# A change to a kernel

A Trainium2 kernel in raw Bass. Each change is traced through the code before it is run; then its result is given, and at the end why.

## The inputs

From the reference program:

~~~python
kernel_name = 'mk_audio_tower_d1_tok_audfeat512_r4_2a58a2'
~~~

The reference program's inputs, by name, type and shape:

~~~text
x: float32 [128, 750, 32]
L0_tok_W: float32 [512, 128]
L0_tok_b: float32 [128]
L0_attn_Wq: float32 [8, 128, 64]
L0_attn_Wk: float32 [8, 128, 64]
L0_attn_Wv: float32 [8, 128, 128]
L0_attn_Wlt: float32 [1024, 128]
L0_ffn_Wr: float32 [128, 8]
L0_ffn_br: float32 [8]
L0_ffn_W1: float32 [8, 128, 512]
L0_ffn_b1: float32 [8, 512]
L0_ffn_W2: float32 [8, 512, 128]
L0_ffn_b2: float32 [8, 128]
~~~

## The kernel

This version passes the check below. Parts that the changes do not touch are left out, as marked.

~~~python
from contextlib import ExitStack
import concourse.bass as bass
from concourse import mybir
ALU = mybir.AluOpType
ACT = mybir.ActivationFunctionType
F32 = mybir.dt.float32
F32R = mybir.dt.float32r
I32 = mybir.dt.int32
AX_X = mybir.AxisListType.X
P = 128
B, L, FEAT = 128, 750, 32
PATCH, STRIDE = 16, 8
S = (L - PATCH) // STRIDE + 1
D = 128
H, E = 8, 64
NE, FF = 8, 512
FC = FF // P
EPS = 1e-5
T = B * S
ROW = STRIDE * FEAT
NROW = S + 1
KC = ROW // P
GB = 4
NG = B // GB
GT = GB * S
HH = H // 2
UN = 2 * GB
WARM = 4
LAG_S, LAG_T, LAG_TK, LAG_M, LAG_V = 1, 2, 3, 4, 8
CT = 512
NCH = T // CT
RT = CT // P
NT = T // P
TURNS = 4
# ... lines 35 to 40 stand in the diff
ROOM = T + TT
TILES = 2 * T // TT + NE - 1
SPARE_ROW = NE * ROOM
SPARE = NE - 1
SORTED_ROWS = SPARE_ROW + SPARE * TT
CEIL = -(-SPARE * TR * ROWW // D)
Y_ROWS = 2 * T + (NE + SPARE) * TT
FIN = 8
FIRST = 4
OUTS = 4
MOST = T // TT
XRING = 6
WRING = 3
W1B = 2 * FF
WB = FC * 2 * D
SETUP = 9
REST = TILES - NE
TABLE_SET = 7
assert 2 * T % TT == 0 and T % CT == 0 and GT <= 512 and HH * S == GT and H * S * D == S * H * D
def at_least(eng, sem, value):
    if isinstance(value, int) and value <= 0:
        return
    eng.wait_ge(sem, value)
# ... lines 64 to 68 left out
def prepared(g, k):
    return UN * (g - 1) + k - 3 if isinstance(g, int) and g < WARM else -1
def exists(g):
    return not isinstance(g, int) or 0 <= g < NG
def build(nc, x, tok_w, tok_b, wq, wk, wv, wlt, wr, br, w1, b1, w2, b2, out):
    ax_dram = nc.dram_tensor("ax_scratch", (T * H * D,), F32, kind="Internal").ap()
    h_dram = nc.dram_tensor("h_scratch", (D, T), F32, kind="Internal").ap()
    sorted_dram = nc.dram_tensor("sorted_scratch", (SORTED_ROWS, ROWW), F32, kind="Internal").ap()
    y_dram = nc.dram_tensor("y_scratch", (Y_ROWS, D), F32, kind="Internal").ap()
    ax_in = ax_dram.rearrange("(b f h i) -> b f h i", f=D, h=H, i=S)
    ax_rows = ax_dram.rearrange("(t c) -> t c", c=H * D)
    x_rows = x.rearrange("b l f -> b (l f)")
    with ExitStack() as ctx, nc.allow_non_contiguous_dma("biases once"):
        def sb(name, shape, dt=F32, stack=ctx):
            return stack.enter_context(nc.sbuf_tensor(name, shape, dt))
        def sem(name):
            return ctx.enter_context(nc.semaphore(name))
        ident = sb("ident", [P, P])
# ... lines 87 to 93 stand in the diff
        osb = [outs[:, s] for s in range(OUTS)]
        wlt_h = sb("wlt_h", [P, AC, D], F32R)
        wlt_l = sb("wlt_l", [P, AC, D], F32R)
        wlt_f = sb("wlt_f", [P, AC - HL, D])
        w1s = sb("w1s", [D, NE, W1B], F32R)
        loading = ExitStack()
        w2room = sb("w2room", [P, NE, WB], stack=loading)
        loading.close()
        w2s = sb("w2s", [P, NE, WB], F32R)
# ... lines 103 to 109 stand in the diff
        power = sb("power", [P, GB])
        rank = sb("rank", [P, RT, NE])
        hidden = ExitStack()
        hid_h = sb("hid_h", [P, FC, TT], F32R, stack=hidden)
        hid_l = sb("hid_l", [P, FC, TT], F32R, stack=hidden)
        hidden.close()
        arow0 = sb("arow0", [P, RT, H * D])
        raw = arow0[:].rearrange("p r n -> p (r n)")
        hch0 = sb("hch0", [D, CT])
        first = ExitStack()
        tokw = sb("tokw", [P, 2 * KC, D], stack=first)
        tokb = sb("tokb", [D, 1], stack=first)
        pair_h = sb("pair_h", [D, H, D], F32R, stack=first)
        pair_l = sb("pair_l", [D, H, D], F32R, stack=first)
        wv_h = sb("wv_h", [D, H, D], F32R, stack=first)
        wv_l = sb("wv_l", [D, H, D], F32R, stack=first)
        w1last_b = sb("w1last_b", [P, NE // 2 * FF], stack=first)
        xin = sb("xin", [NROW, 2, GB, ROW], stack=first)
# ... lines 128 to 154 left out
        val = sb("val", [D, 2, GB, HH, S], stack=first)
        w1last_a = w2room[:].rearrange("p e n -> p (e n)")[:, 2 * H * GT:2 * H * GT + NE // 2 * FF]
        w1last = (w1last_a, w1last_b[:])
        wv_raw = val[:].rearrange("d a b h i -> d (a b h i)")[:, 0:H * D].rearrange("d (h f) -> d h f", h=H)
        first.close()
        h1tok = sb("h1tok", [P, NT, D])
        padi = sb("padi", [1, NE], I32)
        whosei = sb("whosei", [1, TILES], I32)
        wherei = sb("wherei", [1, TILES], I32)
        ready = sb("ready", [1, 2], I32)
        fillers = sb("fillers", [1, 2])
        real = sb("real", [1, 2], I32)
        second = ExitStack()
        arow = [arow0, sb("arow1", [P, RT, H * D], stack=second)]
        hch = [hch0, sb("hch1", [D, CT], stack=second)]
        aT_h = sb("aT_h", [P, TURNS, CT], F32R, stack=second)
        aT_l = sb("aT_l", [P, TURNS, CT], F32R, stack=second)
        aT_f = sb("aT_f", [P, AC - HL, CT], stack=second)
# ... lines 173 to 179 stand in the diff
        lg = sb("lg", [P, RT, NE], stack=second)
        eq = sb("eq", [P, RT, NE], stack=second)
        key = sb("key", [P, RT, NE], stack=second)
        one = sb("one", [P, 2, RT, NE], stack=second)
        mask_line = sb("mask_line", [P, 2 * RT, NE], F32R, stack=second)
        mask = mask_line[:, RT - 1:2 * RT - 1]
        upto = sb("upto", [P, RT, NE], F32R, stack=second)
        place = sb("place", [P, RT, NE], stack=second)
        top = sb("top", [P, 8, RT], stack=second)
        base = sb("base", [P, NE], stack=second)
        seat = sb("seat", [P, 2, RT, NE], stack=second)
        posf = sb("posf", [P, 2, RT], stack=second)
        posi = sb("posi", [P, 2, 2, RT], I32, stack=second)
        trow = sb("trow", [P, 2, 2, RT, ROWW], stack=second)
        blank = sb("blank", [P, 2, TR, ROWW], stack=second)
        spare_rows = h1tok[:, NT - CEIL:NT].rearrange("p n d -> p (n d)")[:, 0:SPARE * TR * ROWW].rearrange(
            "p (k r w) -> p k r w", k=SPARE, r=TR)
        ebase = sb("ebase", [P, NE], stack=second)
# ... lines 198 to 204 left out
        jump = sb("jump", [1, NE], stack=second)
        tile_no = sb("tile_no", [1, REST], stack=second)
        past = sb("past", [1, REST, NE], stack=second)
        jumps = sb("jumps", [1, REST, NE], stack=second)
        ahead = sb("ahead", [1, REST], stack=second)
        second.close()
        third = ExitStack()
        tin = sb("tin", [P, XRING, TR, ROWW], stack=third)
        w1t = sb("w1t", [D, 2, W1B], F32R, stack=third)
        w2t = sb("w2t", [P, WRING, WB], F32R, stack=third)
        x_h = sb("x_h", [D, 2, TT], F32R, stack=third)
        x_l = sb("x_l", [D, 2, TT], F32R, stack=third)
        yT = sb("yT", [D, 2, TT], stack=third)
        ytok = sb("ytok", [P, 2, TR, D], stack=third)
        third.close()
        fourth = ExitStack()
        yroom = sb("yroom", [P, FIN - FIRST, 2, RT, D], stack=fourth)
        sb("tile_room", [P, 8240], stack=fourth)
# ... lines 223 to 234 stand in the diff
        ws_2 = [sem(f"ws_2_{e}") for e in range(NE)]
        cs = sem("cs")
        qkT_done, qkT_kept, pair_done, pair_kept = (sem(n) for n in ("qkT_done", "qkT_kept", "pair_done", "pair_kept"))
        split_v, split_lt, high_kept, low_kept, split_c = (sem(n) for n in (
            "split_v", "split_lt", "high_kept", "low_kept", "split_c"))
        ws_b1, ws_last, w1_based, ws_b2 = (sem(n) for n in ("ws_b1", "ws_last", "w1_based", "ws_b2"))
        x_in = [sem("x_in0"), sem("x_in1")]
        xT_done, xT_kept, h_done, h_kept, h_out = (sem(n) for n in ("xT_done", "xT_kept", "h_done", "h_kept", "h_out"))
        htok_done, sixes_kept, moments_kept, var_kept, xcent_kept, rstd_kept, xtok_kept = (sem(n) for n in (
            "htok_done", "sixes_kept", "moments_kept", "var_kept", "xcent_kept", "rstd_kept", "xtok_kept"))
        xnT_kept, xnh_kept, xnl_kept, xn_done, xtokh_kept, xtokl_kept = (sem(n) for n in (
            "xnT_kept", "xnh_kept", "xnl_kept", "xn_done", "xtokh_kept", "xtokl_kept"))
        z_done, z_kept = sem("z_done"), sem("z_kept")
        score_done, peak_kept, cent_kept, exp_kept, total_kept, inv_kept = (sem(n) for n in (
            "score_done", "peak_kept", "cent_kept", "exp_kept", "total_kept", "inv_kept"))
        prob_kept, probT_done, probTh_kept, probTl_kept = (sem(n) for n in (
            "prob_kept", "probT_done", "probTh_kept", "probTl_kept"))
        mix_done, mixh_kept, mixl_kept, val_done, val_kept = (sem(n) for n in (
            "mix_done", "mixh_kept", "mixl_kept", "val_done", "val_kept"))
        val_out = [sem("val_out0"), sem("val_out1")]
        a_in = [sem("a_in0"), sem("a_in1")]
        aT_done, aTh_kept, aTl_kept, proj_done, h1_kept = (sem(n) for n in (
# ... lines 257 to 264 stand in the diff
        passed, padi_kept, table_set, ready_kept, blanks_in = (sem(n) for n in (
            "passed", "padi_kept", "table_set", "ready_kept", "blanks_in"))
        pads_set = sem("pads_set")
        table, pads_in, spares_in = (sem(n) for n in ("table", "pads_in", "spares_in"))
        tile_in = [sem(f"tile_in{i}") for i in range(XRING)]
        w1_in = [sem("w1_in0"), sem("w1_in1")]
        w2_in = [sem(f"w2_in{i}") for i in range(WRING)]
        xt_done, xh_kept, xl_kept = (sem(n) for n in ("xt_done", "xh_kept", "xl_kept"))
        hid_done, hidh_kept, hidl_kept, part_done = (sem(n) for n in ("hid_done", "hidh_kept", "hidl_kept", "part_done"))
        yT_kept, yt_done, ytok_kept = (sem(n) for n in ("yT_kept", "yt_done", "ytok_kept"))
        y_out = [sem("y_out0"), sem("y_out1")]
        y_in = [sem(f"y_in{i}") for i in range(FIN)]
        sum1_kept, sum2_kept, real_kept = sem("sum1_kept"), sem("sum2_kept"), sem("real_kept")
        out_sent = [sem(f"out_sent{i}") for i in range(OUTS)]
        Z_FIRST = {6: 9, 7: 11}
        Z_MID = {2: 5, 3: 7, 5: 8}
        Z_THEN = {1: 4, 2: 6, 6: 10}
        NR = 20
        block = ctx.enter_context(nc.Block())
        mm = nc.tensor.matmul
        def three(dst, wh, wl, vh, vl, start, stop):
            mm(dst, wh, vh, start=start, stop=False)
            mm(dst, wh, vl, start=False, stop=False)
            return mm(dst, wl, vh, start=False, stop=stop)
# ... lines 289 to 345 left out
                eng.wait_ge(val_out[half], 16 * NG)
        @block.sync
        def _(sp):
            def load_x(g, i, q):
                at_least(sp, xT_done, KC * (g - 1))
                if isinstance(g, int):
                    src = x_rows[g * GB:(g + 1) * GB, 0:NROW * ROW]
                else:
                    src = x_rows[bass.ds(g * GB, GB), 0:NROW * ROW]
                sp.dma_start(xin[:, q], src.rearrange("b (r c) -> r b c", c=ROW)).then_inc(x_in[q], 16)
            def store_h(g):
                at_least(sp, h_kept, g + 1)
                dst = h_dram[:, g * GT:(g + 1) * GT] if isinstance(g, int) else h_dram[:, bass.ds(g * GT, GT)]
                sp.dma_start(dst, hT[:]).then_inc(h_out, 16)
            def load_a(c, i, q):
                at_least(sp, aT_done, AC * (c - 1))
                at_least(sp, h1_kept, c - 1)
                if isinstance(c, int):
# ... lines 364 to 370 stand in the diff
            sp.wait_ge(x_in[0], 16)
            load_x(1, 0, 1)
            sp.dma_start(wv_raw, wv.rearrange("h d f -> d h f")).then_inc(ws_v, 16)
            store_h(0)
            def step(g, k, i, q):
                nxt = g + 1
                if k == 0 and exists(g + 2):
                    load_x(g + 2, i + 1, q)
                if k == 3 and exists(nxt):
                    store_h(nxt)
                if isinstance(g, int) and g == WARM - 1 and k == 5:
                    sp.wait_ge(pads_set, 2)
                    for e in range(NE):
                        sp.dma_start(sorted_dram[e * ROOM:e * ROOM + TT, :].rearrange("(p r) w -> p r w", p=P),
                                     pad_rows[:]).then_inc(blanks_in, 16)
                if isinstance(g, int) and g == NG - 1 and k == 0:
                    sp.wait_ge(low_kept, NE)
                    for half in (0, 1):
# ... lines 389 to 391 left out
                if h % HH == HH - 1 and exists(gv):
                    half = h // HH
                    at_least(sp, val_kept, H * gv + h + 1)
                    dst = ax_in[gv * GB:(gv + 1) * GB] if isinstance(gv, int) else ax_in[bass.ds(gv * GB, GB)]
                    sp.dma_start(dst[:, :, half * HH:(half + 1) * HH, :].rearrange("b f h i -> f b (h i)"),
# ... lines 397 to 424 left out
            def load_tile(n, i, q):
                if isinstance(n, int) and n < NE:
                    rows = sorted_dram[n * ROOM:n * ROOM + TT, :]
                else:
                    row = sp.value_load(wherei[0:1, bass.ds(n, 1)], min_val=0, max_val=SORTED_ROWS - TT)
                    rows = sorted_dram[bass.ds(row, TT), :]
                at_least(sp, y_out[q % 2], 16 * TR * (XRING // 2 * (i - 1) + q // 2 + 1))
                sp.dma_start(tin[:, q], rows.rearrange("(p r) w -> p r w", p=P)).then_inc(tile_in[q], 16)
            sp.wait_ge(proj_done, AC * NCH)
            sp.wait_ge(h1_kept, NCH - 1)
# ... lines 435 to 470 left out
            def rows(ap, c, first):
                sl = slice(first + c * CT, first + (c + 1) * CT) if isinstance(c, int) else bass.ds(c * CT + first, CT)
                return ap[sl, :].rearrange("(p r) d -> p r d", p=P)
            def load_y(c, i, q):
# ... lines 475 to 478 left out
                for choice in (0, 1):
                    sp.dma_start(yin[q][:, choice], rows(y_dram, c, (1 - choice) * T)).then_inc(y_in[q], 16)
# ... lines 481 to 483 left out
        def _(pool):
# ... lines 485 to 489 left out
            const(pool.memset(ident[:], 0.0))
# ... lines 491 to 494 left out
            const(pool.memset(before[:], 1.0))
            pool.wait_ge(cs, count[0])
            const(pool.affine_select(out=ident[:], in_=ident[:], compare_op=ALU.not_equal, fill=1.0, base=0,
# ... lines 498 to 500 left out
            const(pool.affine_select(out=before[:], in_=before[:], compare_op=ALU.is_gt, fill=0.0, base=0,
# ... lines 502 to 508 left out
            def scale_prob(g, k):
# ... lines 510 to 513 left out
                nc.gpsimd.tensor_tensor(prob[:, k % 2], expo[:, k % 2],
                                        inv[:, k % 2].unsqueeze(2).to_broadcast([S, HH, S]), ALU.mult).then_inc(prob_kept, 1)
# ... lines 516 to 519 left out
            def scale_xtok(g):
# ... lines 521 to 524 left out
                nc.gpsimd.tensor_tensor(xtok[:], xcent[:], rstdA[:].unsqueeze(2).to_broadcast([S, GB, D]),
                                        ALU.mult).then_inc(xtok_kept, 1)
# ... lines 527 to 591 left out
            for half in (0, 1):
                lay(pool.iota(trow[:, half, :, :, D:D + 1].bitcast(I32), pattern=[[-T, 2], [1, RT]],
                              base=T + (half - 2) * CT, channel_multiplier=RT))
            lay(pool.memset(trow[:, :, :, :, D - 1:D], 1.0))
# ... lines 596 to 618 left out
            def root2(c, q):
                pool_waits((var2_kept, c + 1), (trow_kept, 2 * c - 2), (mask_kept, c - 1))
                nc.gpsimd.tensor_tensor(rstdB[:, q], varB[:], power[:], ALU.pow).then_inc(rstd2_kept, 1)
            def scatter(c, q, first, last):
                if isinstance(c, int) and c == 0 and first == 0:
                    pool_waits((blanks_in, 16 * NE))
                if first == 0:
                    pool_waits((trow_kept, 2 * c + 2), (posi_kept, c + 1))
                for choice, r in [(k // RT, k % RT) for k in range(first, last)]:
                    pool.indirect_dma_start(
                        out=sorted_dram, out_offset=bass.IndirectOffsetOnAxis(ap=posi[:, q, choice, r:r + 1], axis=0),
                        in_=trow[:, q, choice, r], in_offset=None).then_inc(scattered[q], 16)
# ... lines 631 to 654 left out
            def add_second(c, i, q):
                at_least(pool, sum1_kept, c + 1)
                nc.gpsimd.tensor_tensor(osb[q % OUTS], osb[q % OUTS], yin[q][:, 1], ALU.add).then_inc(sum2_kept, 1)
            blocks(pool, NCH, FIN, add_second)
        @block.scalar
        def _(act):
            A = nc.scalar.activation
# ... lines 662 to 665 left out
            def keep_xT(g, c, room=front_ps[1]):
                at_least(act, xT_done, KC * g + c + 1)
                at_least(act, h_done, g)
                A(xT[:, c], room[:, 0:GB * NROW].rearrange("p (b r) -> p b r", b=GB), ACT.Copy).then_inc(xT_kept, 1)
            def keep_h(g):
# ... lines 671 to 673 left out
                A(hT[:], front_ps[0][:, 0:GT], ACT.Identity, bias=tokb[:]).then_inc(h_kept, 1)
            def keep_xnh(g, q):
# ... lines 676 to 678 left out
                A(xn_h[:], front_ps[0][:, 0:GT], ACT.Copy).then_inc(xnh_kept, 1)
            def keep_xnT(g, q):
                at_least(act, xn_done, g + 1)
                at_least(act, score_done, UN * (g - 1))
                A(xnT[:, q], front_ps[0][:, 0:GT], ACT.Copy).then_inc(xnT_kept, 1)
            def keep_z(g, h, room=front_ps[1]):
                at_least(act, z_done, H * g + h + 1)
                at_least(act, score_done, UN * (g - 1) + (h // HH + 1) * GB)
                A(z[:, :, h, :], room[:, 0:GT].rearrange("d (b j) -> d b j", b=GB), ACT.Copy).then_inc(z_kept, 1)
# ... lines 688 to 690 left out
            A(total[:, 0], ones[0:S, 0:HH], ACT.Copy)
# ... lines 692 to 704 left out
            def step(g, k, i, q):
                gt, kt = back(g, k, LAG_TK)
                if exists(gt):
# ... lines 708 to 710 left out
                    A(probT_h[:, kt % 2], probT_ps[kt % 2][0:S, 0:GT].rearrange("j (h i) -> j h i", h=HH),
                      ACT.Copy).then_inc(probTh_kept, 1)
# ... lines 713 to 717 left out
                if exists(gm):
# ... lines 719 to 722 left out
                    A(mix_h[:, half * HH:(half + 1) * HH, b, :],
                      mix_ps[:, 0:GT].rearrange("d (h i) -> d h i", h=HH), ACT.Copy).then_inc(mixh_kept, 1)
                keep_zs(g, k, Z_MID)
                if exists(g):
# ... lines 727 to 729 left out
                    A(expo[:, k % 2], cent[:, k % 2], ACT.Exp, scale=1.0 / E).then_inc(exp_kept, 1)
                gv, h = back(g, k, LAG_V)
                if exists(gv):
# ... lines 733 to 737 left out
                    A(val[:, half, :, h % HH, :], val_ps[:, 0:GT].rearrange("f (b i) -> f b i", b=GB),
                      ACT.Copy).then_inc(val_kept, 1)
                keep_zs(g, k, Z_THEN)
                if k == 0 and exists(g + 1):
                    keep_h(g + 1)
                if k in (3, 4) and exists(g + 2):
                    keep_xT(g + 2, k - 3)
                j = prepared(g, k)
                if j >= 1 and j % 2 == 1 and (j - 1) // 2 < NE:
                    e = (j - 1) // 2
                    act.wait_ge(w1_based, e + 1)
                    A(w1s[:, e, 0:FF], raw[:, e * FF:(e + 1) * FF], ACT.Copy).then_inc(high_kept, 1)
            steps_first(act, step)
            first_part_computed(act)
            def keep_aTh(c, j):
                m = AC * c + j
                at_least(act, aT_done, m + 1)
                at_least(act, proj_done, m - TURNS + 1)
                dst = aT_h[:, j % TURNS] if j < HL else aT_f[:, j - HL]
                A(dst, turn_ps[j % TURNS][:], ACT.Copy).then_inc(aTh_kept, 1)
            def keep_squares(c, q, half):
# ... lines 759 to 765 stand in the diff
                at_least(act, shift_kept, c + 1)
# ... lines 767 to 781 stand in the diff
            for j in range(AC):
                keep_aTh(0, j)
            def chunk(c, i, q, more):
                for j in range(AC):
                    if more:
                        keep_aTh(c + 1, j)
                    if j == 1:
                        keep_res(c, q)
                    if j in (2, 3):
                        keep_squares(c, q, j - 2)
                    if j == AC - 1:
                        keep_trow(c, q, 0)
                        keep_trow(c, q, 1)
                        keep_gapexp(c)
                    if isinstance(c, int) and 1 <= c <= NE and j == 0:
                        act.wait_ge(ws_2[c - 1], 16)
                        A(w2split[:, c - 1, :, 0], w2raw[:, c - 1, :, 1], ACT.Copy).then_inc(high_kept, 1)
            steps_second(act, chunk)
            def keep_x(n, q):
                at_least(act, xt_done, n + 1)
                at_least(act, hid_done, FC * (n - 1))
                A(x_h[:, q % 2], xt_ps[:], ACT.Copy).then_inc(xh_kept, 1)
            def keep_hid(n, f):
                at_least(act, hid_done, FC * n + f + 1)
                at_least(act, part_done, FC * (n - 1) + f + 1)
                A(hid_h[:, f], hid_ps[f][:], ACT.Relu).then_inc(hidh_kept, 1)
            def keep_yT(m, b, e):
                at_least(act, part_done, FC * (m + 1))
                at_least(act, yt_done, m - 1)
                bias = b2T[:, e:e + 1] if isinstance(e, int) else b2T[:, bass.ds(e, 1)]
                A(yT[:, b % 2], y_ps[b % 2][:], ACT.Identity, bias=bias).then_inc(yT_kept, 1)
# ... lines 813 to 842 left out
        def _(dve):
            V = nc.vector
            dve.wait_ge(cs, 9)
            for j in range(4):
                dve.wait_ge(qkT_done, j + 1)
                V.tensor_copy(raw[0:E, 2048 + 512 * j:2048 + 512 * (j + 1)], bank[2 + j][0:E, :]).then_inc(qkT_kept, 1)
            def split_pair(j):
                dve.wait_ge(pair_done, j + 1)
                src = bank[6 + j][:].rearrange("p (h d) -> p h d", h=4)
# ... lines 852 to 864 left out
            def keep_var(g):
                dve.wait_ge(moments_kept, g + 1)
                at_least(dve, rstd_kept, g)
                V.tensor_scalar(varA[:].unsqueeze(2), moments[:, :, 1:2], EPS, None, ALU.add).then_inc(var_kept, 1)
            def keep_xcent(g):
                dve.wait_ge(moments_kept, g + 1)
                at_least(dve, xtok_kept, g)
                V.tensor_tensor(xcent[:], front_ps[0][0:S, :].rearrange("t (b d) -> t b d", b=GB),
                                moments[:, :, 0:1].to_broadcast([S, GB, D]), ALU.subtract).then_inc(xcent_kept, 1)
# ... lines 874 to 885 left out
            def split_rest(k):
                if k == 0:
                    dve.wait_ge(ws_small, 3 * 16)
                    V.tensor_copy(ones_r[:], ones[:]).then_inc(split_c, 1)
                    V.tensor_copy(before_r[:], before[:]).then_inc(split_c, 1)
# ... lines 891 to 904 left out
            def step(g, k, i, q):
                gs, ks = back(g, k, LAG_S)
                if exists(gs):
                    n = UN * gs + ks
                    at_least(dve, exp_kept, n + 1)
                    V.tensor_reduce(total[:, ks % 2], expo[:, ks % 2], AX_X, ALU.add).then_inc(total_kept, 1)
# ... lines 911 to 924 left out
                if exists(g):
# ... lines 926 to 928 left out
                    V.tensor_tensor(cent[:, k % 2], sc, peak[:, k % 2].unsqueeze(2).to_broadcast([S, HH, S]),
# ... lines 930 to 948 left out
                    keep_sixes(g + 1)
                if k == 2 and exists(g + 1):
                    keep_xcent(g + 1)
                if k == 4 and exists(g + 1):
                    keep_xnl(g + 1)
                if isinstance(g, int) and g == 0:
                    split_rest(k)
            steps_first(dve, step)
            first_part_computed(dve)
            def keep_aTl(c, j):
                at_least(dve, aTh_kept, AC * c + j + 1)
                at_least(dve, proj_done, AC * c + j - TURNS + 1)
                V.tensor_tensor(aT_l[:, j % TURNS], turn_ps[j % TURNS][:], aT_h[:, j % TURNS].bitcast(F32),
                                ALU.subtract).then_inc(aTl_kept, 1)
            def keep_h1(c, i, q):
                at_least(dve, proj_done, AC * (c + 1))
                if isinstance(c, int):
                    dve.wait_ge(a_in[q], 32 * (c // 2 + 1))
# ... lines 967 to 978 stand in the diff
                V.tensor_scalar(varB[:], varB[:], EPS, None, ALU.add).then_inc(var2_kept, 1)
            step_no = [0]
            wide = lambda a: a.unsqueeze(2).to_broadcast([P, RT, NE])
            def link(c, ins):
                step_no[0] += 1
                ins.then_inc(route, 1)
                dve.wait_ge(route, NR * c + step_no[0])
            def take_logits(c, q):
# ... lines 987 to 994 stand in the diff
                link(c, V.tensor_reduce(m, lg[:], AX_X, ALU.max))
                link(c, V.tensor_tensor(eq[:], lg[:], wide(m), ALU.is_equal))
            def first_of_equals(c, which):
                kk = top[:, 4 + which]
                link(c, V.tensor_tensor(key[:], eq[:], rank[:], ALU.mult))
                link(c, V.tensor_reduce(kk, key[:], AX_X, ALU.max))
                link(c, V.tensor_tensor(one[:, 1 - which], rank[:], wide(kk), ALU.is_equal))
            def without_first(c):
                link(c, V.scalar_tensor_tensor(lg[:], one[:, 1], -3.0e38, lg[:], ALU.mult, ALU.add))
            def chosen(c):
                at_least(dve, count_done, c)
                step_no[0] += 1
                V.tensor_tensor(mask, one[:, 0], one[:, 1], ALU.add).then_inc(route, 1)
                V.tensor_tensor(top[:, 2], top[:, 1], top[:, 0], ALU.subtract).then_inc(gap_kept, 1)
                dve.wait_ge(route, NR * c + step_no[0])
                line = mask_line[:].bitcast(F32)
                windows = bass.AP(tensor=line.tensor, offset=line.offset,
                                  ap=[list(line.ap[0]), [NE, RT], [1, NE], [NE, RT]])
                with nc.allow_low_precision("whole numbers up to 4"):
                    V.tensor_reduce(upto[:], windows, AX_X, ALU.add).then_inc(mask_kept, 1)
            def weigh(c, q):
                at_least(dve, gapexp_kept, c + 1)
                at_least(dve, scattered[q], 16 * 2 * RT * (c // 2) if isinstance(c, int) else 8 * 2 * RT * (c - q))
                dve.wait_ge(goal_kept, SETUP)
                gate = [trow[:, q, choice, :, D + 1:D + 2] for choice in (0, 1)]
                ratio = top[:, 3].unsqueeze(2)
                mine = trow[:, q, :, :, D:D + 1].bitcast(I32)
                link(c, V.tensor_scalar(top[:, 6], top[:, 3], 1.0, None, ALU.add))
                link(c, V.reciprocal(gate[1], top[:, 6].unsqueeze(2)))
                V.tensor_scalar(mine, mine, 2 * CT, None, ALU.add)
                V.tensor_tensor(gate[0], gate[1], ratio, ALU.mult)
            def rows_of(c, q):
                at_least(dve, count_done, c + 1)
                link(c, V.tensor_tensor(place[:], count_ps[:, 64:64 + RT * NE].rearrange("p (r e) -> p r e", r=RT),
                                        base[:].unsqueeze(1).to_broadcast([P, RT, NE]), ALU.add))
                link(c, V.tensor_tensor(base[:], count_ps[:, 64 + RT * NE:64 + (RT + 1) * NE], base[:], ALU.add))
                link(c, V.tensor_tensor(seat[:], one[:], place[:].unsqueeze(1).to_broadcast([P, 2, RT, NE]), ALU.mult))
                link(c, V.tensor_reduce(posf[:], seat[:], AX_X, ALU.add))
                V.tensor_copy(posi[:, q], posf[:]).then_inc(posi_kept, 1)
# ... lines 1034 to 1045 stand in the diff
                    lined[0] += 1
                    ins.then_inc(ready_kept, 1)
                    dve.wait_ge(ready_kept, lined[0])
                nxt(V.tensor_tensor(held[:], base[0:1], ebase[0:1], ALU.subtract))
                nxt(V.tensor_reduce(least[:, 0:1], held[:], AX_X, ALU.min))
                nxt(V.tensor_scalar(least[:, 1:2], least[:, 0:1], float(TT), -16.0 * 2 * RT, ALU.is_ge, ALU.mult))
                for half in (0, 1):
                    V.tensor_scalar(ready[:, half:half + 1], least[:, 1:2], 16.0 * 2 * RT * ((NCH + 1 - half) // 2), None,
                                    ALU.add).then_inc(ready_kept, 1)
            CHOSEN = 14
            def chunk(c, i, q, more):
                after_first = not isinstance(c, int) or c > 0
                keep_h1(c, i, q)
                for j in range(AC):
                    if j == 4:
                        keep_var2(c)
                    if more and j < HL:
                        keep_aTl(c + 1, j)
# ... lines 1064 to 1092 left out
            def then(ins):
                done[0] += 1
                ins.then_inc(route, 1)
                dve.wait_ge(route, NR * NCH + done[0])
            V.tensor_copy(padi[:], base[0:1, :]).then_inc(padi_kept, 1)
            def count_tiles():
                dve.wait_ge(table_set, TABLE_SET)
                then(V.tensor_tensor(held[:], base[0:1], ebase[0:1], ALU.subtract))
                then(V.tensor_tensor(holds[:], held[:].unsqueeze(2).to_broadcast([1, NE, MOST - 1]),
                                     starts[:].unsqueeze(1).to_broadcast([1, NE, MOST - 1]), ALU.is_gt))
                then(V.tensor_reduce(more_line[:, NE:2 * NE], holds[:], AX_X, ALU.add))
                line = more_line[:]
                windows = bass.AP(tensor=line.tensor, offset=line.offset + 1, ap=[list(line.ap[0]), [1, NE], [1, NE]])
                then(V.tensor_reduce(cum[:], windows, AX_X, ALU.add))
                then(V.scalar_tensor_tensor(jump[:], more_line[:, NE:2 * NE], -float(TT), rooms[:], ALU.mult, ALU.add))
            def list_tiles():
                then(V.tensor_tensor(past[:], tile_no[:].unsqueeze(2).to_broadcast([1, REST, NE]),
                                     cum[:].unsqueeze(1).to_broadcast([1, REST, NE]), ALU.is_ge))
                then(V.tensor_reduce(ahead[:], past[:], AX_X, ALU.add))
                then(V.tensor_scalar(whosei[:, NE:TILES], ahead[:], float(NE - 1), None, ALU.min))
                then(V.tensor_tensor(jumps[:], past[:], jump[:].unsqueeze(1).to_broadcast([1, REST, NE]), ALU.mult))
                then(V.tensor_reduce(ahead[:], jumps[:], AX_X, ALU.add))
                then(V.scalar_tensor_tensor(ahead[:], tile_no[:], float(TT), ahead[:], ALU.mult, ALU.add))
                V.tensor_scalar(wherei[:, NE:TILES], ahead[:], float(TT), None, ALU.add).then_inc(table, 1)
            def count_fillers():
                for half in (0, 1):
                    then(V.tensor_reduce(fillers[:, half:half + 1], past[:, half:REST:2, NE - 1], AX_X, ALU.add))
                for half in (0, 1):
                    V.tensor_scalar(real[:, half:half + 1], fillers[:, half:half + 1], -16.0 * TR,
                                    16.0 * TR * ((TILES + 1 - half) // 2), ALU.mult, ALU.add).then_inc(real_kept, 1)
# ... lines 1123 to 1129 left out
            def weigh_y(m, b):
# ... lines 1131 to 1135 left out
                V.tensor_tensor(ytok[:, b % 2], yt_ps[:].rearrange("p (r d) -> p r d", r=TR),
                                tin[:, b, :, D + 1:D + 2].to_broadcast([P, TR, D]), ALU.mult).then_inc(ytok_kept, 1)
# ... lines 1138 to 1155 left out
            def add_first(c, i, q):
# ... lines 1157 to 1159 left out
                V.tensor_tensor(osb[q % OUTS], yin[q][:, 0], res, ALU.add).then_inc(sum1_kept, 1)
            dve.wait_ge(res_kept, NCH)
            blocks(dve, NCH, FIN, add_first)
        @block.tensor
        def _(pe):
            pe.wait_ge(cs, 9)
            def turn_x(g, c, i, q, room=front_ps[1], opening=False):
# ... lines 1167 to 1172 left out
                for b in range(GB):
                    ins = nc.tensor.transpose(room[:, b * NROW:(b + 1) * NROW],
                                              xin[:, q, b, c * P:(c + 1) * P], ident[0:NROW, 0:NROW])
                ins.then_inc(xT_done, 1)
            def embed(g, piece):
# ... lines 1178 to 1182 left out
                ins = mm(front_ps[0][:, 0:GT], tokw[:, late * KC + c], xT[:, c, :, late:late + S],
# ... lines 1184 to 1186 left out
            def turn_first(g):
                at_least(pe, h_kept, g + 1)
                for b in range(GB):
                    ins = nc.tensor.transpose(front_ps[0][0:S, b * D:(b + 1) * D], hT[:, b * S:(b + 1) * S], ident[:])
                ins.then_inc(htok_done, 1)
            def turn_xn(g):
                at_least(pe, xtok_kept, g + 1)
                for b in range(GB):
                    ins = nc.tensor.transpose(front_ps[0][:, b * S:(b + 1) * S], xtok[:, b], ident[0:S, 0:S])
# ... lines 1196 to 1215 left out
            for j in range(4):
                for m in range(4):
                    o = (4 * j + m) * E
                    ins = nc.tensor.transpose(bank[2 + j][0:E, m * D:(m + 1) * D], raw[:, o:o + E], ident[:])
# ... lines 1220 to 1222 left out
            for j in range(2):
                for m in range(4):
# ... lines 1225 to 1227 left out
                    ins = mm(bank[6 + j][:, m * D:(m + 1) * D], qT, kT, start=True, stop=True)
# ... lines 1229 to 1238 left out
            def step(g, k, i, q):
                if exists(g):
# ... lines 1241 to 1244 left out
                    mm(score_ps[k % 2][0:S, 0:GT], xnT[:, q, b * S:(b + 1) * S], z[:, b, half * HH:(half + 1) * HH, :],
# ... lines 1246 to 1264 left out
                if exists(gt):
# ... lines 1266 to 1268 left out
                    for m in range(HH):
                        ins = nc.tensor.transpose(probT_ps[kt % 2][0:S, m * S:(m + 1) * S], prob[:, kt % 2, m], ident[0:S, 0:S])
# ... lines 1271 to 1291 left out
            def turn_a(c, j, q):
                m = AC * c + j
                if j == 0:
                    if isinstance(c, int):
                        pe.wait_ge(a_in[q], 32 * (c // 2 + 1))
                    else:
                        pe.wait_ge(a_in[q], 16 * (c - q + 2))
# ... lines 1299 to 1301 left out
                    at_least(pe, aTl_kept, HL * (c - 1) + j + TURNS + 1)
                else:
                    at_least(pe, aTh_kept, m - TURNS + 1)
                for r in range(RT):
                    ins = nc.tensor.transpose(turn_ps[j % TURNS][:, r * P:(r + 1) * P], arow[q][:, r, j * P:(j + 1) * P], ident[:])
                ins.then_inc(aT_done, 1)
            def project(c, j):
                m = AC * c + j
                if j == 0:
                    at_least(pe, h1_kept, c)
                at_least(pe, aTh_kept, m + 1)
                if j >= HL:
                    mm(proj_ps[:], wlt_f[:, j - HL], aT_f[:, j - HL], start=False, stop=j == AC - 1).then_inc(proj_done, 1)
                    return
                at_least(pe, aTl_kept, HL * c + j + 1)
                three(proj_ps[:], wlt_h[:, j], wlt_l[:, j], aT_h[:, j % TURNS], aT_l[:, j % TURNS],
                      j == 0, False).then_inc(proj_done, 1)
            def turn_h(c, q):
# ... lines 1320 to 1333 stand in the diff
                   start=True, stop=False)
                ins = mm(count_ps[:, 64 + NE:64 + (RT + 1) * NE], ones_r[:], upto[:].rearrange("p r e -> p (r e)"),
                         start=False, stop=True)
                ins.then_inc(count_done, 1)
            mm(count_ps[:, 0:NE], center[:], wrs[:], start=True, stop=True).then_inc(wrc_done, 1)
            for j in range(AC + LAG_P):
                if j < AC:
                    turn_a(0, j, 0)
                if j >= LAG_P:
                    project(0, j - LAG_P)
            def chunk(c, i, q, more):
                for j in range(AC + LAG_P):
                    if more and j < AC:
                        turn_a(c + 1, j, 1 - q)
                    if j == 0 and (not isinstance(c, int) or c > 0):
# ... lines 1349 to 1358 stand in the diff
            pe.wait_ge(trow_kept, 2 * NCH)
            pe.wait_ge(res_kept, NCH)
            def turn_tile(n, i, q):
                at_least(pe, tile_in[q % XRING], 16 * (i + q // XRING + 1))
                at_least(pe, xl_kept, n)
                for r in range(TR):
                    ins = nc.tensor.transpose(xt_ps[:, r * P:(r + 1) * P], tin[:, q % XRING, r, 0:D], ident[:])
                ins.then_inc(xt_done, 1)
            def first_layer(n, i, q, f):
                b = q % 2
                if f == 0:
                    at_least(pe, xl_kept, n + 1)
                    at_least(pe, w1_in[b], 16 * (XRING // 2 * i + q // 2 + 1))
                at_least(pe, hidl_kept, FC * (n - 1) + f + 1)
                high, low = (w1t[:, b, half * FF + f * P:half * FF + (f + 1) * P] for half in (0, 1))
                three(hid_ps[f][:], high, low, x_h[:, b], x_l[:, b], True, True).then_inc(hid_done, 1)
            def second_layer(n, i, q, f):
                b = q % 2
# ... lines 1377 to 1382 left out
            def turn_y(m, b):
                at_least(pe, yT_kept, m + 1)
                at_least(pe, ytok_kept, m)
                for r in range(TR):
                    ins = nc.tensor.transpose(yt_ps[:, r * D:(r + 1) * D], yT[:, b, r * P:(r + 1) * P], ident[:])
# ... lines 1388 to 1427 left out
~~~

## The check

Each version is built for the chip and then run in the instruction-level simulator with its race detector on. The run must end, and the outputs must be finite and agree with the reference within bounds. A version can fail by a data race, a semaphore race, a deadlock, NaN or inf, wrong values, a read of memory that it has not written, or a refusal by the build. The simulator fills memory that was never written with NaN and refuses most reads of bytes that still belong to an earlier tile.

## Change 1, to the kernel above

~~~diff
--- before.py
+++ after.py
@@ -35,6 +35,7 @@
 LAG_P = 2
 HL = 6
 AC = H * D // P
+LW = D + NE + 1
 ROWW = D + 2
 TT = 512
 TR = TT // P
@@ -87,7 +88,8 @@
         center = sb("center", [P, P])
         average = sb("average", [P, 1])
         ones = sb("ones", [P, P])
-        before = sb("before", [P, P])
+        turnw = sb("turnw", [D, LW])
+        before, wrc = turnw[:, 0:P], turnw[:, D:LW]
         closing = ExitStack()
         outs = sb("outs", [P, OUTS, RT, D], stack=closing)
         closing.close()
@@ -103,7 +105,6 @@
         w2raw, w2split = (t[:].rearrange("p e (c h d) -> p e c h d", c=FC, h=2) for t in (w2room, w2s))
         b2T = sb("b2T", [D, NE])
         wrs = sb("wrs", [D, NE])
-        wrc = sb("wrc", [D, NE + 1])
         brs = sb("brs", [P, NE])
         before_r = sb("before_r", [P, P], F32R)
         ones_r = sb("ones_r", [P, P], F32R)
@@ -173,7 +174,8 @@
         h1 = sb("h1", [D, 2, CT], stack=second)
         square = sb("square", [P, RT, D], stack=second)
         sb("behind_tiles", [P, 1072], stack=second)
-        lean = sb("lean", [P, RT], stack=second)
+        lgraw = sb("lgraw", [P, RT, NE + 1], stack=second)
+        lean = lgraw[:, :, NE]
         varB = sb("varB", [P, RT], stack=second)
         rstdB = sb("rstdB", [P, 2, RT], stack=second)
         shift = sb("shift", [P, 2, RT], stack=second)
@@ -223,12 +225,15 @@
         yearly = sb("yearly", [P, FIRST, 2, RT, D], stack=fourth)
         yin = [yearly[:, s] if s < FIRST else yroom[:, s - FIRST] for s in range(FIN)]
         fourth.close()
-        bank = [ctx.enter_context(nc.psum_tensor(f"bank{i}", [P, 512], F32)) for i in range(8)]
+        bank = [ctx.enter_context(nc.psum_tensor(f"bank{i}", [P, 512], F32))[:] for i in (0, 1)]
+        pair_ps = ctx.enter_context(nc.psum_tensor("pair_ps", [P, 1024], F32))
+        bank += [pair_ps[:, 0:512], pair_ps[:, 512:1024]]
+        bank += [ctx.enter_context(nc.psum_tensor(f"bank{i}", [P, 512], F32))[:] for i in (4, 5, 6, 7)]
         front_ps, score_ps, probT_ps, mix_ps, val_ps = bank[0:2], bank[2:4], bank[4:6], bank[6], bank[7]
         opening_x, opening_z = ((front_ps[1], bank[2]), (bank[4], bank[5])), (front_ps[1], bank[2], bank[3], bank[4])
-        turn_ps, proj_ps, tok_ps = (bank[0], bank[1], bank[4], bank[7]), bank[2], bank[3]
-        count_ps, logit_ps = bank[5], bank[6]
-        lg_ps = logit_ps[:, 0:RT * (NE + 1)].rearrange("p (r e) -> p r e", r=RT)
+        turn_ps, proj_ps, count_ps = (bank[0], bank[1], bank[4], bank[7]), bank[6], bank[5]
+        hl_ps = pair_ps[:].rearrange("p (a n) -> p a n", a=2)[:, :, 0:2 * LW].rearrange("p a (b w) -> p a b w", b=2)
+        tok_ps = [hl_ps[:, r // 2, r % 2, 0:D] for r in range(RT)]
         xt_ps, hid_ps, y_ps, yt_ps = bank[0], bank[1:5], bank[5:7], bank[7]
         ws_small, ws_tok, ws_qk, ws_v, ws_lt, ws_1 = (sem(n) for n in (
             "ws_small", "ws_tok", "ws_qk", "ws_v", "ws_lt", "ws_1"))
@@ -257,8 +262,8 @@
             "aT_done", "aTh_kept", "aTl_kept", "proj_done", "h1_kept"))
         wrc_done, wrc_kept, lean_kept, square_kept, var2_kept, rstd2_kept, shift_kept = (sem(n) for n in (
             "wrc_done", "wrc_kept", "lean_kept", "square_kept", "var2_kept", "rstd2_kept", "shift_kept"))
-        lg_done, route, mask_kept, gap_kept, gapexp_kept, count_done, posi_kept = (sem(n) for n in (
-            "lg_done", "route", "mask_kept", "gap_kept", "gapexp_kept", "count_done", "posi_kept"))
+        route, mask_kept, gap_kept, gapexp_kept, count_done, posi_kept = (sem(n) for n in (
+            "route", "mask_kept", "gap_kept", "gapexp_kept", "count_done", "posi_kept"))
         trow_kept, res_done, res_kept, goal_kept = (sem(n) for n in (
             "trow_kept", "res_done", "res_kept", "goal_kept"))
         scattered = [sem("scattered0"), sem("scattered1")]
@@ -364,7 +369,7 @@
                     rows, cols = ax_rows[c * CT:(c + 1) * CT, :], h_dram[:, c * CT:(c + 1) * CT]
                 else:
                     rows, cols = ax_rows[bass.ds(c * CT, CT), :], h_dram[:, bass.ds(c * CT, CT)]
-                sp.dma_start(arow[q][:], rows.rearrange("(p r) n -> p r n", p=P)).then_inc(a_in[q], 16)
+                sp.dma_start(arow[q][:], rows.rearrange("(r p) n -> p r n", p=P)).then_inc(a_in[q], 16)
                 sp.dma_start(hch[q][:], cols).then_inc(a_in[q], 16)
             load_x(0, 0, 0)
             sp.dma_start(tokw[:], tok_w.rearrange("(c p) d -> p c d", p=P)).then_inc(ws_tok, 16)
@@ -759,7 +764,7 @@
                 at_least(act, lean_kept, c + 1)
                 at_least(act, rstd2_kept, c)
                 for r in range(RT // 2 * half, RT // 2 * (half + 1)):
-                    ins = A(square[:, r], tok_ps[:, r * D:(r + 1) * D], ACT.Square, scale=D ** -0.5, bias=lean[:, r:r + 1],
+                    ins = A(square[:, r], tok_ps[r], ACT.Square, scale=D ** -0.5, bias=lean[:, r:r + 1],
                             accum_out=varB[:, r:r + 1])
                 ins.then_inc(square_kept, 1)
             def keep_trow(c, q, half):
@@ -767,15 +772,15 @@
                 at_least(act, scattered[q], 16 * 2 * RT * (c // 2) if isinstance(c, int) else 8 * 2 * RT * (c - q))
                 act.wait_ge(goal_kept, SETUP)
                 for r in range(RT // 2 * half, RT // 2 * (half + 1)):
-                    ins = A(trow[:, q, :, r, 0:D - 1], tok_ps[:, r * D:(r + 1) * D - 1].unsqueeze(1).to_broadcast([P, 2, D - 1]),
+                    ins = A(trow[:, q, :, r, 0:D - 1], tok_ps[r][:, 0:D - 1].unsqueeze(1).to_broadcast([P, 2, D - 1]),
                             ACT.Identity, scale=rstdB[:, q, r:r + 1], bias=shift[:, q, r:r + 1])
                 ins.then_inc(trow_kept, 1)
             def keep_res(c, q):
-                at_least(act, res_done, c + 1)
+                at_least(act, lean_kept, c + 1)
                 if isinstance(c, int) and c == NE:
                     act.wait_ge(spares_in, 16 * SPARE)
                 dst = h1tok[:, c * RT:(c + 1) * RT] if isinstance(c, int) else h1tok[:, bass.ds(c * RT, RT)]
-                A(dst, tok_ps[:].rearrange("p (r d) -> p r d", r=RT), ACT.Copy).then_inc(res_kept, 1)
+                A(dst.rearrange("p (a b) d -> p a b d", a=2), hl_ps[:, :, :, 0:D], ACT.Copy).then_inc(res_kept, 1)
             def keep_gapexp(c):
                 at_least(act, gap_kept, c + 1)
                 A(top[:, 3], top[:, 2], ACT.Exp).then_inc(gapexp_kept, 1)
@@ -967,12 +972,11 @@
                 else:
                     dve.wait_ge(a_in[q], 16 * (c - q + 2))
                 at_least(dve, res_done, c - 1)
-                V.tensor_tensor(h1[:, q].rearrange("d (r p) -> d r p", r=RT), proj_ps[:].rearrange("d (r p) -> d r p", r=RT),
-                                hch[q][:].rearrange("d (p r) -> d r p", r=RT), ALU.add).then_inc(h1_kept, 1)
+                V.tensor_tensor(h1[:, q], proj_ps[:], hch[q][:], ALU.add).then_inc(h1_kept, 1)
             def keep_lean(c):
-                at_least(dve, lg_done, c + 1)
+                at_least(dve, res_done, c + 1)
                 at_least(dve, square_kept, 2 * c)
-                V.tensor_copy(lean[:].unsqueeze(2), lg_ps[:, :, NE:NE + 1]).then_inc(lean_kept, 1)
+                V.tensor_copy(lgraw[:].rearrange("p (a b) e -> p a b e", a=2), hl_ps[:, :, :, D:LW]).then_inc(lean_kept, 1)
             def keep_var2(c):
                 at_least(dve, square_kept, 2 * c + 2)
                 at_least(dve, rstd2_kept, c)
@@ -987,8 +991,8 @@
                 step_no[0] = 0
                 at_least(dve, trow_kept, 2 * c - 2)
                 at_least(dve, rstd2_kept, c + 1)
-                V.scalar_tensor_tensor(shift[:, q], lean[:], D ** 0.5, rstdB[:, q], ALU.mult, ALU.mult).then_inc(shift_kept, 1)
-                link(c, V.tensor_tensor(lg[:], lg_ps[:, :, 0:NE], wide(rstdB[:, q]), ALU.mult))
+                V.scalar_tensor_tensor(shift[:, q], lean, D ** 0.5, rstdB[:, q], ALU.mult, ALU.mult).then_inc(shift_kept, 1)
+                link(c, V.tensor_tensor(lg[:], lgraw[:, :, 0:NE], wide(rstdB[:, q]), ALU.mult))
                 link(c, V.tensor_tensor(lg[:], lg[:], brs[:].unsqueeze(1).to_broadcast([P, RT, NE]), ALU.add))
             def largest(c, which):
                 m = top[:, which]
@@ -1034,12 +1038,13 @@
             dve.wait_ge(wrc_done, 1)
             V.memset(wrc[:, NE:NE + 1], -(D ** -1.5)).then_inc(wrc_kept, 1)
             V.tensor_copy(wrc[:, 0:NE], count_ps[:, 0:NE]).then_inc(wrc_kept, 1)
+            V.tensor_copy(turnw[:, 0:D], ident[:]).then_inc(wrc_kept, 1)
             for j in range(HL):
                 keep_aTl(0, j)
             first_part_over(dve)
             V.tensor_scalar(mask_line[:], ident[:, 0:2 * RT * NE].rearrange("p (r e) -> p r e", e=NE), 0.0, None,
                             ALU.mult).then_inc(wrc_kept, 1)
-            dve.wait_ge(wrc_kept, 3)
+            dve.wait_ge(wrc_kept, 4)
             def first_tiles_ready():
                 lined = [0]
                 def nxt(ins):
@@ -1320,14 +1325,10 @@
                 at_least(pe, h1_kept, c + 1)
                 at_least(pe, trow_kept, 2 * c)
                 at_least(pe, res_kept, c)
+                tokens = h1[:, q].rearrange("d (p r) -> d r p", r=RT)
                 for r in range(RT):
-                    ins = nc.tensor.transpose(tok_ps[:, r * D:(r + 1) * D], h1[:, q, r * P:(r + 1) * P], ident[:])
+                    ins = mm(hl_ps[:, r // 2, r % 2], tokens[:, r], turnw[:], start=True, stop=True)
                 ins.then_inc(res_done, 1)
-            def logits(c, q):
-                at_least(pe, mask_kept, c)
-                for r in range(RT):
-                    ins = mm(lg_ps[:, r], h1[:, q, r * P:(r + 1) * P], wrc[:], start=True, stop=True)
-                ins.then_inc(lg_done, 1)
             def count(c):
                 at_least(pe, mask_kept, c + 1)
                 mm(count_ps[:, 64:64 + (RT + 1) * NE], before_r[:], mask_line[:, RT - 1:2 * RT].rearrange("p r e -> p (r e)"),
@@ -1349,10 +1350,9 @@
                         count(c - 1)
                     if j == 1:
                         turn_h(c, q)
-                        logits(c, q)
                     if more and j >= LAG_P:
                         project(c + 1, j - LAG_P)
-            pe.wait_ge(wrc_kept, 3)
+            pe.wait_ge(wrc_kept, 4)
             steps_second(pe, chunk)
             count(NCH - 1)
             pe.wait_ge(posi_kept, NCH)
~~~

### Trace

1. Hunks in order.
 - `LW = D + NE + 1` = 137.
 - `before` becomes `turnw[:, 0:P]` and `wrc` becomes `turnw[:, D:LW]`; the old `wrc` goes.
 - `lean` becomes column NE of the new `lgraw` [128, 4, 9].
 - Banks become access patterns. Banks 2 and 3 become the `pair_ps` tensor; `proj_ps` moves from bank 2 to 6; `tok_ps` becomes four slices of `hl_ps`; `logit_ps` goes.
 - `lg_done` goes.
 - `load_a` reads rows as `(r p)`.
 - The ACT reads of `keep_squares` and `keep_trow` take `tok_ps[r]`; `keep_res` reads `hl_ps` and waits on `lean_kept`.
 - `keep_h1` is a plain add.
 - `keep_lean` copies nine columns per r into `lgraw`; `take_logits` reads it.
 - A third `wrc_kept` writer copies `ident`, and the counts go from 3 to 4.
 - `turn_h` uses matmuls against `turnw`; `logits` goes.

2. Is the token order kept? `arow[q][p, r]` is now token r*128+p of the chunk. `turn_a` puts block r's transpose at columns r*128 onward, so projection column n is token n. `hch` column n is token n, so the plain add matches. `tokens = h1[:, q].rearrange("d (p r) -> d r p", r=RT)` gives `tokens[:, r]` column p = token 4p+r. For r=0, p=1 that is token 4; for r=3, p=127 it is 511. Before, `hch ... "d (p r) -> d r p"` put token 4p+r at column r*128+p, so `tok_ps[r]`, `h1tok`, `trow` and the iota ids still see token 4p+r.

3. Are the new matmuls legal and correct? The stationary operand is [128, 128] fp32 with a 16-byte step, the moving operand [128, 137] fp32, the output [128, 137]. In a bank, b=0 covers columns 0..136 and b=1 covers 137..273, below 512; `a` selects bank 2 or 3. Each matmul has `start=True, stop=True`. The second start in a bank clears bits, not data, and nothing accumulates, so the first result survives, as the Trainium skill's PSUM page states. Columns 0..127 give h1 transposed; 128..135 the raw logits; 136 the sum times -(D**-1.5), the former `lean`.

4. Who writes `turnw` before PE reads it? The Pool memset and select fill `before`; DVE copies it to `before_r` in `split_rest(0)`. Much later on DVE come the `wrc` memset, the `wrc[:, 0:NE]` copy and `V.tensor_copy(turnw[:, 0:D], ident[:])`, then the mask_line op. That makes four increments, and `pe.wait_ge(wrc_kept, 4)` stands before `steps_second`. DVE's overwrite stands behind `dve.wait_ge(wrc_done, 1)`, and PE raises `wrc_done` after its wait for `split_c` 2, which DVE's read of `before` raises. The three `turnw` writes are disjoint columns. All 137 are written before `turn_h(0)`.

5. Does moving `proj_ps` to bank 6, the former `mix_ps`, hit late readers? `project(0, 0)` needs `aTh_kept` 1, hence `turn_a(0, 0)`, hence `a_in`. The text of `first_part_computed` is left out, but `act.wait_ge`-style lines on `val_out` reach `16 * NG`, and the stores wait on `val_kept`, which follows the mix splits. The exact wait line before the first `load_a` is not printed. ACT and DVE also run `keep_aTh` and `keep_aTl` after their mix reads in queue order. Between chunks, `project(c+1, 0)` waits on `h1_kept` c+1, after DVE read the bank. No other second-part user of bank 6 remains.

6. Do ACT and DVE now collide in banks 2 and 3? Any two engines in one bank and quadrant collide, reads included, per the same PSUM page. In chunk c, DVE's read is `keep_lean(c)`; `lean_kept` c+1 comes at its completion. ACT's `keep_res` waits on `lean_kept`, c+1; `keep_squares` waits on the same; `keep_trow` on `shift_kept`, which follows. For the next chunk, `keep_lean(c+1)` waits on `res_done` c+2. PE raises that only after `turn_h(c+1)` waits on `trow_kept` 2c+2 and `res_kept` c+1, after every ACT read of chunk c. For c=0 those bounds are 0 and skipped, with score reads far behind. At c=22, the last, PE waits `trow_kept` 46 and `res_kept` 23 before the tile part. The old `keep_res` wait on `res_done` would have collided here; the new wait closes it.

7. What went with `logits`? `at_least(pe, mask_kept, c)` kept PE from overwriting logits in PSUM. They now sit in `lgraw`, which DVE alone writes. `count(c - 1)` just before also waits on `mask_kept` c. `keep_lean(c)` overwriting `lgraw` needs the ACT squares' bias reads finished: `at_least(dve, square_kept, 2 * c)`. DVE's own readers, `shift` and the linked `lg` multiply, are past: the first through `trow_kept` and `res_done`, the second through `link`.

8. Is `h1` reuse safe? `keep_h1(c)` waits on `res_done` c-1, after `turn_h(c-2)`'s last matmul. `turn_h` is the only reader, and matmuls complete in program order.

9. Can the later `keep_res` deadlock? ACT at j=1 issues `keep_aTh(c+1, 1)`, then waits for `lean_kept` c+1; its `keep_aTh(c+1, 2)` comes after. DVE needs `res_done` c+1. PE issues `turn_h(c)` at j=1 after `turn_a(c+1, 0..1)`, needing only previous-chunk `trow_kept` and `res_kept` plus `h1_kept` c+1, which `keep_h1(c)` gives at the chunk's head. So `keep_lean` can run if DVE reaches it without `keep_aTl(c+1, 2)`, which needs `aTh_kept` from after the blocked spot. Its call is in the left-out lines 1064 to 1092. Formerly the first wait on `lean_kept` stood at j=2, so a call after `keep_aTl(c+1, 2)` would have worked then and would hang now; a call at j=0 or 1 works. The printed lines show `keep_var2` at j=4 before `keep_aTl`, and nothing that places `keep_lean` late. This remains an unseen point, not a finding.

10. Operands. `keep_lean` copies [128, 2, 2, 9] fp32 from one PSUM tensor over two banks to SBUF on DVE; `keep_res` copies [128, 2, 2, 128] on ACT. Steps w=137 and 512 lie along the partition, and dim 0 is the partition. `lean[:, r:r + 1]` is a [128, 1] pointer scalar. The shapes in the `shift` op are [128, 4] throughout. `bank[i][:]` on an access pattern still slices.

11. Space. `lgraw` takes 144 bytes against 16; `turnw` takes 548 against 512+36. To `hch0` the sum is 96536, with `h1tok` and the small rows 144120, `second` to `behind_tiles` 193464, through `ebase` 207864, then 3272 for the last five: 211136 plus the left-out lines 198 to 204. `held`, `holds` (704), `starts`, `more_line`, `cum`, `rooms` and `least` would come to about 960, near 212100 against about 212,800. The growth of 128 appears to fit. `lgraw` still starts after 49344 bytes, exactly where `third` ends, so tiles do not reach it.

12. Weighing. No printed line gives a race, an unwritten read, a wrong order or an illegal operand. The riskiest new access is DVE reading banks 2 and 3, which ACT also reads; `at_least(act, lean_kept, c + 1)` in `keep_res` closes it. The remaining doubt is a hang if the unseen `keep_lean` call sits past j=1, and then a tight space total. The forecast is that the version passes.

Verdict before the run: it passes the check (chance of passing: 77 in 100).

### Result

The version passed the check. It also gave the right result on a Trainium2 chip.

## Why change 1 passed

A near version failed with a data race:

~~~text
PsumBankConflict: PSUM bank conflict (core 0): Activation READ(pair_ps) and the earlier DVE READ(pair_ps) both use PSUM bank 2, partitions 0-31, and nothing orders them: the earlier instruction is DVE instruction #1917 and engine Activation is only synchronized with DVE instructions through #1914.
Prior Instruction I-6035 : DVE TensorCopy wait:S[res_done]>=1 out=[dt.float32@lean_set:[[4, 128], [1, 4]]] in=[dt.float32@pair_ps_set+136:[[1024, 128], [512, 2], [137, 2]]]  update:S[lean_kept]++1
[cut]
~~~

From that version to this one (the hunks that bear on the fault; 3 others are left out):

~~~diff
--- before.py
+++ after.py
@@ -176,5 +175,6 @@
         square = sb("square", [P, RT, D], stack=second)
         sb("behind_tiles", [P, 1072], stack=second)
-        lean = sb("lean", [P, RT], stack=second)
+        lgraw = sb("lgraw", [P, RT, NE + 1], stack=second)
+        lean = lgraw[:, :, NE]
         varB = sb("varB", [P, RT], stack=second)
         rstdB = sb("rstdB", [P, 2, RT], stack=second)
@@ -777,5 +777,5 @@
                 ins.then_inc(trow_kept, 1)
             def keep_res(c, q):
-                at_least(act, res_done, c + 1)
+                at_least(act, lean_kept, c + 1)
                 if isinstance(c, int) and c == NE:
                     act.wait_ge(spares_in, 16 * SPARE)
@@ -974,9 +974,8 @@
                 at_least(dve, res_done, c - 1)
                 V.tensor_tensor(h1[:, q], proj_ps[:], hch[q][:], ALU.add).then_inc(h1_kept, 1)
-            two = lambda a: a.rearrange("p (a b) -> p a b", a=2)
             def keep_lean(c):
                 at_least(dve, res_done, c + 1)
                 at_least(dve, square_kept, 2 * c)
-                V.tensor_copy(two(lean[:]).unsqueeze(3), hl_ps[:, :, :, LW - 1:LW]).then_inc(lean_kept, 1)
+                V.tensor_copy(lgraw[:].rearrange("p (a b) e -> p a b e", a=2), hl_ps[:, :, :, D:LW]).then_inc(lean_kept, 1)
             def keep_var2(c):
                 at_least(dve, square_kept, 2 * c + 2)
@@ -993,7 +992,6 @@
                 at_least(dve, trow_kept, 2 * c - 2)
                 at_least(dve, rstd2_kept, c + 1)
-                V.scalar_tensor_tensor(shift[:, q], lean[:], D ** 0.5, rstdB[:, q], ALU.mult, ALU.mult).then_inc(shift_kept, 1)
-                link(c, V.tensor_tensor(lg[:].rearrange("p (a b) e -> p a b e", a=2), hl_ps[:, :, :, D:D + NE],
-                                        two(rstdB[:, q]).unsqueeze(3).to_broadcast([P, 2, 2, NE]), ALU.mult))
+                V.scalar_tensor_tensor(shift[:, q], lean, D ** 0.5, rstdB[:, q], ALU.mult, ALU.mult).then_inc(shift_kept, 1)
+                link(c, V.tensor_tensor(lg[:], lgraw[:, :, 0:NE], wide(rstdB[:, q]), ALU.mult))
                 link(c, V.tensor_tensor(lg[:], lg[:], brs[:].unsqueeze(1).to_broadcast([P, RT, NE]), ALU.add))
             def largest(c, which):
~~~

The change puts h1's transpose, the raw logits and `lean` into the same two banks, `pair_ps`. Formerly ACT read `tok_ps` in bank 3 and DVE read `lg_ps` in bank 6, so separate banks kept the two readers apart. The PSUM skill page states the deciding rule: two engines in one bank and quadrant collide, even when both read. The message applies it: two reads of `pair_ps`, bank 2, partitions 0-31, unordered.

In the near version, in chunk 0, `keep_res` and `keep_lean` both waited only on `res_done`, and neither waited on the other. The printed DVE instruction I-6035 waits `S[res_done]>=1`, writes `lean_set` and increments `lean_kept`: it is `keep_lean` of chunk 0. The Activation instruction is not in the printed part of the message. Of ACT's reads of `pair_ps` in the chunk, those of `keep_squares` and `keep_trow` come behind `lean_kept` and `shift_kept`, which leaves the copy in `keep_res`.

Here `at_least(act, lean_kept, c + 1)` makes that copy wait until DVE's read has completed. `keep_squares` waits on `lean_kept` too, and `keep_trow` on `shift_kept`.

The near version also read logits from `hl_ps` in `take_logits`, after `lean_kept`. Now `keep_lean` moves all nine columns into `lgraw` in one copy, so `lg` comes from SBUF and DVE has no later read of `pair_ps` in the chunk. DVE returns only after `res_done` c+2, which `turn_h` raises after `trow_kept` 2c+2 and `res_kept` c+1.

The trace in hindsight. Step 6 decided it: it followed ACT's and DVE's reads of banks 2 and 3 and named `at_least(act, lean_kept, c + 1)` as the line that removes the collision. The space sums of step 11, recounted, give 193464, 207864 and 211136, and `third` takes 49344; its last 960 bytes are a guess at left-out declarations, which the successful build settles as fitting. Step 9 left the place of the `keep_lean` call open because lines 1064 to 1092 are left out; the run ended, so the call does not hang there. Step 5 rested on the unprinted text before the first `load_a`; the pass shows no race reported on bank 6.

To carry over. When results read by two engines are merged into one PSUM bank, check that every pair of reads by different engines is ordered, since two engines' unordered reads of one bank and quadrant collide as well. A wait on the producer alone does not order the two readers.
